# A change to a kernel

A Trainium2 kernel in raw Bass. Each change is traced through the code before it is run; then its result is given, and at the end why.

## The inputs

The reference program's inputs, by name, type and shape:

~~~text
L0_attn_x: float32 [16, 512, 256]
L0_attn_Wq: float32 [512, 256]
L0_attn_Wkv_down: float32 [64, 256]
L0_attn_Wk_up: float32 [512, 64]
L0_attn_Wv_up: float32 [512, 64]
L0_attn_Wo: float32 [256, 512]
L0_ffn_w_gate: float32 [704, 256]
L0_ffn_w_up: float32 [704, 256]
L0_ffn_w_down: float32 [256, 704]
~~~

## The kernel

This version passes the check below. Parts that the changes do not touch are left out, as marked.

~~~python
from contextlib import ExitStack
import concourse.bass as bass
from concourse import mybir
ALU = mybir.AluOpType
ACT = mybir.ActivationFunctionType
AX = mybir.AxisListType
F32 = mybir.dt.float32
F32R = mybir.dt.float32r
U32 = mybir.dt.uint32
P = 128
BLOCK = 16
EXPONENT = 0x7F800000
MAGIC = 1.5 * 2.0 ** 22
# ... lines 14 to 20 stand in the diff
    def plus(self, d):
        return At(self.c + d, self.k, self.i)
    def over(self, n):
        return At(self.c // n, self.k // n, self.i)
    def times(self, n, d=0):
        return At(self.c * n + d, self.k * n, self.i)
    def value(self):
        return self.c if self.i is None else self.i * self.k + self.c
    def n(self, per=1, add=0):
        return self.times(per, add).value()
    def any(self, per=1, add=0):
        return self.i is not None or self.c * per + add > 0
    def within(self, n):
        return self.i is not None or 0 <= self.c < n
def transformer_layer(nc, x, Wq, Wkv_down, Wk_up, Wv_up, Wo, w_gate, w_up, w_down, out):
    B, T, D = x.shape
    R = Wkv_down.shape[0]
    HD = Wq.shape[0]
    DH = 64
    H = HD // DH
    I = w_gate.shape[0]
    PAIRS = H // 2
    CH = T // P
    KD = D // P
    HALF = I // 2
    IB = [(a, min(P, HALF - a)) for a in range(0, HALF, P)]
    NB = len(IB)
    SLOTS = B * H
    assert R == DH == 64 and H == 2 * CH and T == 512 and KD == 2 and HALF % BLOCK == 0 and NB == 3
    assert B % 2 == 0 and B >= 6
    with ExitStack() as ctx:
        def sb(name, shape, dt=F32):
            return ctx.enter_context(nc.sbuf_tensor(name, shape, dt))
        def sem(name):
            return ctx.enter_context(nc.semaphore(name))
        x_in = sb("x_in", [P, 2, CH, D])
        acc = sb("acc", [P, 2, CH, D])
        xn = sb("xn", [P, 2, D])
        xq = sb("xq", [P, 2, D])
        xt_hi = sb("xt_hi", [P, 2, 2 * KD, T], F32R)
        xt_lo = sb("xt_lo", [P, 2, 2 * KD, T], F32R)
# ... lines 62 to 68 stand in the diff
        raw = sb("raw", [P, 2, T])
        inv_b = sb("inv_b", [R, 2, T])
        on = sb("on", [P, T])
        on_hi = sb("on_hi", [P, PAIRS, T], F32R)
        on_lo = sb("on_lo", [P, PAIRS, T], F32R)
        hid = sb("hid", [P, 2, HALF])
# ... lines 75 to 86 stand in the diff
        wd_lo = sb("wd_lo", [P, 2, NB, D], F32R)
        wqk_hi = sb("wqk_hi", [P, KD, H * R], F32R)
        wqk_lo = sb("wqk_lo", [P, KD, H * R], F32R)
        wov_hi = sb("wov_hi", [P, PAIRS, D], F32R)
        wov_lo = sb("wov_lo", [P, PAIRS, D], F32R)
# ... lines 92 to 98 left out
        stats = sb("stats", [P, 2, 6])
        mean_var = sb("mean_var", [P, 2, 2])
        rstd = sb("rstd", [P, 2, 2])
        minus_half = sb("minus_half", [P, 1])
# ... lines 103 to 105 left out
        NR = -(-I // P)
        gate_w = pflat[:, 0:NR * D].rearrange("p (n d) -> p n d", d=D)
# ... lines 108 to 113 left out
        up_w = aflat[:, 0:NR * D].rearrange("p (n d) -> p n d", d=D)
# ... lines 115 to 123 left out
        m0, m1, m2 = psum("m0"), psum("m1"), psum("m2")
        x_loaded = [[sem(f"x_loaded{b}{c}") for c in range(CH)] for b in range(2)]
        w_loaded = sem("w_loaded")
        f_loaded = sem("f_loaded")
# ... lines 128 to 138 stand in the diff
        xt_psum = sem("xt_psum")
        xt_hi_done = sem("xt_hi_done")
        xt_lo_done = sem("xt_lo_done")
        lat_psum = sem("lat_psum")
        lat_hi_done = sem("lat_hi_done")
        lat_lo_done = sem("lat_lo_done")
# ... lines 145 to 148 left out
        q_hi_done = sem("q_hi_done")
        q_lo_done = sem("q_lo_done")
# ... lines 151 to 162 left out
        inv_spread = sem("inv_spread")
        on_done = sem("on_done")
        on_hi_done = sem("on_hi_done")
        on_lo_done = sem("on_lo_done")
        gate_psum = sem("gate_psum")
        up_psum = sem("up_psum")
# ... lines 169 to 175 stand in the diff
        down_psum = sem("down_psum")
        down_taken = sem("down_taken")
        wov_psum = sem("wov_psum")
        out_done = sem("out_done")
        out_stored = [[sem(f"out_stored{b}{j}") for j in range(2)] for b in range(2)]
        def next_chunk(t):
            s = t.over(H)
            n = s.plus(1).times(CH, t.c % H)
            return n if t.c % H < CH and n.within(B * CH) else None
        def norm_chunk(t):
            return next_chunk(t.plus(1))
        def q_pair(t):
            m = t.plus(3).over(2)
            return m if t.c % 2 and m.within(B * PAIRS) else None
        def lat_seq(t):
            s = t.over(H).plus(1)
            return s if t.c % H == 4 and s.within(B) else None
# ... lines 193 to 195 left out
        def wov_half(t):
            s = t.over(H).plus(-1)
            m = s.times(2, t.c % H - 3)
            return m if t.c % H in (3, 4) and m.within(B * 2) else None
# ... lines 200 to 203 left out
        LEAD = [At(c) for c in range(-H - 1, 0)]
        TAIL = [At(SLOTS + c) for c in range(5)]
        def lead_slots(slot):
            for t in LEAD:
                slot(t)
# ... lines 209 to 218 left out
        def early_jobs():
            yield ("lat", None, P, KD * P, wl_hi[:, :, :].rearrange("p k c -> p (k c)"),
                   wl_lo[:, :, :].rearrange("p k c -> p (k c)"), 1.0)
            for k in range(KD):
                yield ("qk", k, P, H * R, wqk_hi[:, k, :], wqk_lo[:, k, :], DH ** -0.5)
            for m in range(0, PAIRS, 2):
                yield ("wo_t", m, P, 2 * D, wo_t[:, m:m + 2, :].rearrange("p a d -> p (a d)"), None, 1.0)
            for m in range(0, PAIRS, 2):
# ... lines 227 to 245 stand in the diff
        for n in range(KD):
            WQUANT += [(down_w[:, n, j * HALF:(j + 1) * HALF], P, HALF) for j in range(2)]
        block = ctx.enter_context(nc.Block())
# ... lines 249 to 254 stand in the diff
            for c in range(CH):
                load_x(At(0), c)
            full = (I // P) * P
            sp.dma_start(wq_w, Wq.rearrange("(n p) d -> p n d", p=P)).then_inc(w_loaded, 16)
# ... lines 259 to 262 left out
            for u in range(2):
                for dst, src in ((wk_bd, Wk_up), (wv_bd, Wv_up)):
                    sp.dma_start(dst[u * DH:(u + 1) * DH, :, u * R:(u + 1) * R],
                                 src.rearrange("(n u p) r -> u p n r", u=2, p=DH)[u]).then_inc(w_loaded, 16)
            for dst, src in ((gate_w, w_gate), (up_w, w_up)):
# ... lines 268 to 274 stand in the diff
                    sp.wait_ge(neg_done, u.n(1, 1))
                    sp.dma_start(q_lo[R:R + 1, u.c % H, :].bitcast(F32), neg_max[:, u.c % 2, :].bitcast(F32)).then_inc(neg_placed[u.c % 2], 16)
                u = t.plus(-3)
                if u.within(SLOTS):
                    sp.wait_ge(inv_stored, u.n(16, 16))
                    sp.dma_start(inv_b[:, u.c % 2, :], inv_rows[u.c % 2:u.c % 2 + 1, :].broadcast_to([R, T])).then_inc(inv_spread, 16)
                u = t.plus(-2)
                if u.within(SLOTS):
                    sp.wait_ge(raw_done, u.n(1, 1))
                    sp.dma_start(den[:, u.c % 2, :], raw[R:R + 1, u.c % 2, :]).then_inc(den_moved, 16)
                    sp.wait_ge(inv_done, u.n(1, 1))
                    sp.dma_start(inv_rows[u.c % 2].rearrange("(p j) -> p j", p=32), inv_den[:, u.c % 2, :]).then_inc(inv_stored, 16)
                m = wov_half(t)
                if m is not None:
                    s, j = m.over(2), m.c % 2
                    if t.i is None:
# ... lines 291 to 299 stand in the diff
                for j in range(2):
                    sp.wait_ge(out_stored[b][j], 16 * B // 2)
        @block.gpsimd
        def _(pool):
            pool.memset(pflat[:, NR * D + KD * I:NR * D + KD * I + 2 * PAIRS * P], 0.0).then_inc(zeroed, 1)
            pool.memset(ident[:, :], 0.0).then_inc(const_ready, 1)
            pool.memset(minus_half[:, :], -0.5).then_inc(const_ready, 1)
# ... lines 307 to 313 stand in the diff
                    pool.wait_ge(inv_spread, u.n(16, 16))
                    if m.any():
                        pool.wait_ge(on_hi_done, m.n())
# ... lines 317 to 333 stand in the diff
        def _(act):
            def jobs(numbers):
                for n in numbers:
                    _, _, rows, cols, hi, _, factor = JOBS[n]
                    act.wait_ge(w_psum, n + 1)
                    act.activation(hi, WBANKS[n % 4][0:rows, 0:cols], ACT.Copy, scale=factor).then_inc(w_hi_done, 1)
            def slot(t):
                def exp(kc):
                    if t.within(SLOTS):
                        act.wait_ge(st_psum, t.n(CH, kc + 1))
                        if t.any(CH, kc + 1 - 2 * CH):
                            act.wait_ge(pv_done, t.n(CH, kc + 1 - 2 * CH))
# ... lines 346 to 362 stand in the diff
                    act.activation(lat[:, s.c % 2, :], m1[:, :], ACT.Copy).then_inc(lat_hi_done, 1)
                    act.activation(lat1[0:R, s.c % 2, :], m1[0:R, :], ACT.Copy).then_inc(lat_hi_done, 1)
                m = q_pair(t)
                if m is not None:
                    act.wait_ge(q_psum, m.n(1, 1))
                    if m.any(2 * CH, 2 * CH - CH * H):
                        act.wait_ge(st_psum, m.n(2 * CH, 2 * CH - CH * H))
                    for u in range(2):
# ... lines 371 to 376 stand in the diff
                    act.wait_ge(xt_psum, n.n(1, 1))
                    act.activation(xt_hi[:, b, :, c * P:(c + 1) * P], m2[:, :].rearrange("p (k q) -> p k q", k=2 * KD),
                                   ACT.Copy).then_inc(xt_hi_done, 1)
                s = ltok_seq(t)
# ... lines 381 to 393 left out
                    act.activation(on_hi[:, m.c % PAIRS, :], on[:, :], ACT.Copy).then_inc(on_hi_done, 1)
                u = t.plus(-1)
                if u.within(SLOTS):
                    act.wait_ge(pv_done, u.n(CH, CH))
# ... lines 398 to 436 stand in the diff
                    if lo is not None:
                        dve.wait_ge(w_hi_done, n + 1)
                        dve.scalar_tensor_tensor(lo, WBANKS[n % 4][0:rows, 0:cols], factor, hi.bitcast(F32),
                                                 ALU.mult, ALU.subtract).then_inc(w_lo_done, 1)
            def max_rows(t, qc):
                u = t.plus(2)
                if u.within(SLOTS):
# ... lines 444 to 449 stand in the diff
                    if u.over(2).any(16):
                        dve.wait_ge(neg_placed[u.c % 2], u.over(2).n(16))
                    dve.tensor_scalar(neg_max[:, u.c % 2, :], m2[0:CH, 0:P], -1.0, None, ALU.mult).then_inc(neg_done, 1)
                if t.within(SLOTS):
                    h = hid[:, t.c % 2, :]
                    dve.wait_ge(tanh_done, t.n(1, 1))
                    dve.scalar_tensor_tensor(h, h, 1.0, m0[:, 0:HALF], ALU.add, ALU.mult).then_inc(silu_done, 1)
# ... lines 457 to 469 stand in the diff
                    s, c, j = u.over(H), u.c % H // 2, u.c % 2
# ... lines 471 to 478 stand in the diff
                            dve.wait_ge(out_stored[s.c % 2][c // 2], s.over(2).n(16))
# ... lines 480 to 490 stand in the diff
                    a = acc[:, s.c % 2, 2 * j:2 * j + 2, :].rearrange("p c d -> p (c d)")
# ... lines 492 to 515 stand in the diff
                    dve.tensor_tensor(lat_tok[:, s.c % 2, :, 0:R], m2[:, :].rearrange("p (c r) -> p c r", c=CH)[:, :, 0:R],
                                      lat_part[:, :, :], ALU.add).then_inc(ltok_done, 1)
                u = t.plus(-2)
                if u.within(SLOTS):
                    dve.wait_ge(den_moved, u.n(16, 16))
# ... lines 521 to 556 stand in the diff
            def limbs(dst, terms):
                ms = [m for lh, ll, rh, rl in terms for m in ((lh, rh), (lh, rl), (ll, rh))]
# ... lines 559 to 568 stand in the diff
                    if kind == "gu":
                        w, k, a, rows = index
                        for r in range(0, rows, P):
                            m = min(P, rows - r)
                            last = pe.transpose(bank[:, r:r + m], w[0:m, a + r // P, k * P:(k + 1) * P], ident[0:m, 0:m])
                    elif kind == "down":
                        a, w = index
                        for k in range(KD):
                            last = pe.transpose(bank[0:w, k * P:(k + 1) * P], down_w[:, k, a:a + w], ident[:, :])
                    elif kind == "lat":
                        for k in range(KD):
                            last = pe.transpose(bank[:, k * P:(k + 1) * P], latw[:, k * P:(k + 1) * P], ident[:, :])
# ... lines 581 to 604 left out
            def m2_free(t):
                if next_chunk(t) is not None:
                    pe.wait_ge(xt_hi_done, next_chunk(t).n(1, 1))
                    pe.wait_ge(xt_lo_done, next_chunk(t).n(1, 1))
# ... lines 609 to 619 stand in the diff
                u = t.plus(2)
                if u.within(SLOTS):
                    s, m = u.over(H), u.over(2)
# ... lines 623 to 630 left out
            def attend(t, kc):
                if t.within(SLOTS):
                    s, h = t.over(H), t.c % H
                    if kc == 0:
                        pe.wait_ge(q_lo_done, t.n(1, 1))
                        pe.wait_ge(neg_placed[t.c % 2], t.over(2).n(16, 16))
                    if t.any(CH, kc - 1):
                        pe.wait_ge(exp_done, t.n(CH, kc - 1))
                    keys = slice(kc * P, (kc + 1) * P)
                    pe.matmul(st[kc % 2][:, :], lat[:, s.c % 2, keys], q_hi[:, h, :], start=True, stop=False)
                    pe.matmul(st[kc % 2][:, :], lat1[:, s.c % 2, keys], q_lo[:, h, :], start=False, stop=True).then_inc(st_psum, 1)
                u = t.plus(-1)
                if u.within(SLOTS):
                    s = u.over(H)
                    if kc == 0:
                        if u.any():
                            pe.wait_ge(raw_done, u.n())
                        pe.wait_ge(ltok_done, s.n(1, 1))
                    pe.wait_ge(exp_done, u.n(CH, kc + 1))
                    pe.matmul(po[:, :], lat_tok[:, s.c % 2, kc, :], probs[:, u.c % 2, kc, :],
                              start=(kc == 0), stop=(kc == CH - 1)).then_inc(pv_done, 1)
            def slot(t):
                if t.within(SLOTS):
                    s, c, j = t.over(H), t.c % H // 2, t.c % 2
# ... lines 655 to 662 stand in the diff
                        cols = slice(off + j * HALF, off + (j + 1) * HALF)
                        limbs(dst[:, 0:HALF], [(xt_hi[:, b, KD + k, tok], xt_lo[:, b, KD + k, tok], wgu_hi[:, k, cols],
                                                wgu_lo[:, k, cols]) for k in range(KD)]).then_inc(done, 1)
                u = t.plus(1)
                if u.within(SLOTS):
                    m2_free(t.plus(-1))
                    pe.wait_ge(mx_taken, u.n(CH, CH))
                    pe.transpose(m2[0:CH, 0:P], row_max[:, u.c % 2, :], ident[:, :]).then_inc(mt_psum, 1)
# ... lines 671 to 683 stand in the diff
                attend(t, 1)
                query_scores(t, 2)
                query_scores(t, 3)
                if u.within(SLOTS):
                    if t.within(SLOTS):
                        pe.wait_ge(silu_done, t.n(1, 1))
                    else:
                        if u.any():
                            pe.wait_ge(down_taken, u.n())
                    pe.wait_ge(ht_lo_done, u.n(1, 1))
# ... lines 694 to 714 stand in the diff
                        pe.wait_ge(hid_done, t.n(1, 1))
                    else:
                        m1_free(t.plus(-1))
                        m1_free(t.plus(-2))
                if s is not None:
                    b = s.c % 2
                    pe.wait_ge(xt_lo_done, s.n(CH, CH))
                    limbs(m1[:, :], [(wl_hi[:, k, :], wl_lo[:, k, :], xt_hi[:, b, k, :], xt_lo[:, b, k, :])
                                     for k in range(KD)]).then_inc(lat_psum, 1)
                m = q_pair(t)
                if m is not None:
# ... lines 726 to 746 stand in the diff
                                                src[:, n.c % 2, k * P:(k + 1) * P], ident[:, :])
                    last.then_inc(xt_psum, 1)
                if s is not None:
                    pe.wait_ge(lat_lo_done, s.n(1, 1))
                    for c in range(CH):
                        last = pe.transpose(m2[:, c * P:(c + 1) * P], lat[:, s.c % 2, c * P:(c + 1) * P].bitcast(F32), ident[:, :])
# ... lines 753 to 764 stand in the diff
_INS = ['L0_attn_x', 'L0_attn_Wq', 'L0_attn_Wkv_down', 'L0_attn_Wk_up', 'L0_attn_Wv_up', 'L0_attn_Wo',
        'L0_ffn_w_gate', 'L0_ffn_w_up', 'L0_ffn_w_down']
def kernel(**inputs):
# ... lines 768 to 777 left out
    shape = inputs['L0_attn_x'].shape
# ... lines 779 to 781 left out
~~~

## The check

Each version is built for the chip and then run in the instruction-level simulator with its race detector on. The run must end, and the outputs must be finite and agree with the reference within bounds. A version can fail by a data race, a semaphore race, a deadlock, NaN or inf, wrong values, a read of memory that it has not written, or a refusal by the build. The simulator fills memory that was never written with NaN and refuses most reads of bytes that still belong to an earlier tile. The race detector takes semaphore waits and drains, with what follows from them, as order. Queue order serves between TensorE's matmuls and transposes, except in the row-tile case below; on another engine it does not order a compute instruction's write after an earlier compute instruction's read, whatever the distance. It also counts as data races, when nothing orders them, two engines on one PSUM bank and 32-partition quadrant, reads included; two matmuls from different row tiles of one tiling mode into one bank and quadrant; and two Pool instructions in which different Q7 cores both read or both write the same 16 partitions, the cores being counted from each operand's start partition. A wait on an engine's compute instruction covers its earlier compute instructions. Most reads of SBUF or PSUM bytes last written under another tensor's name are refused, padding included.

## Change 1, to the kernel above

~~~diff
--- before.py
+++ after.py
@@ -14,7 +14,8 @@
 LEAST_SCALE = 1e-12
 SHRINK = 1.0 + 2.0 ** -22
 LN_EPS = 1e-5
-QUANT_STEPS = 10
+SCALE_STEPS = 4
+ROUND_STEPS = 4
 class At:
     def __init__(self, c, k=0, i=None):
         self.c, self.k, self.i = c, k, i
@@ -62,7 +63,6 @@
         lat = sb("lat", [P, 2, T], F32R)
         lat1 = sb("lat1", [R + 1, 2, T], F32R)
         lat_tok = sb("lat_tok", [P, 2, CH, P])
-        lat_part = sb("lat_part", [P, CH, R])
         q_hi = sb("q_hi", [P, H, T], F32R)
         q_lo = sb("q_lo", [R + 1, H, T], F32R)
         probs = sb("probs", [P, 2, CH, T])
@@ -75,12 +75,12 @@
         hq = sb("hq", [P, 2, NB * P])
         ht_hi = sb("ht_hi", [P, 2, NB, P], F32R)
         ht_lo = sb("ht_lo", [P, 2, NB, P], F32R)
-        qa = sb("qa", [P, HALF])
-        qe = sb("qe", [P, HALF])
-        amax = sb("amax", [P, HALF // BLOCK])
-        scale = sb("scale", [P, HALF // BLOCK])
-        scale_up = sb("scale_up", [P, HALF // BLOCK])
-        inv_scale = sb("inv_scale", [P, HALF // BLOCK])
+        h_norm = sb("h_norm", [P, HALF])
+        x_norm = sb("x_norm", [P, D])
+        lat_part = x_norm[:, :].rearrange("p (c r) -> p c r", c=CH)
+        NBH, NBX = HALF // BLOCK, D // BLOCK
+        h_small = sb("h_small", [P, 2, 4, NBH])
+        x_small = sb("x_small", [P, 2, 4, NBX])
         wgu_hi = sb("wgu_hi", [P, KD, 2 * I], F32R)
         wgu_lo = sb("wgu_lo", [P, KD, 2 * I], F32R)
         wd_hi = sb("wd_hi", [P, 2, NB, D], F32R)
@@ -128,11 +128,17 @@
         ones_ready = sem("ones_ready")
         const_ready = sem("const_ready")
         zeroed = sem("zeroed")
-        w_step = sem("w_step")
+        w_scales = sem("w_scales")
+        w_norm_done = sem("w_norm_done")
+        w_round = sem("w_round")
+        wq_done = sem("wq_done")
         w_psum = sem("w_psum")
         w_hi_done = sem("w_hi_done")
         w_lo_done = sem("w_lo_done")
-        x_step = sem("x_step")
+        x_scales = sem("x_scales")
+        x_norm_done = sem("x_norm_done")
+        x_round = sem("x_round")
+        xq_done = sem("xq_done")
         stats_step = sem("stats_step")
         rstd_step = sem("rstd_step")
         xn_done = sem("xn_done")
@@ -169,7 +175,10 @@
         tanh_done = sem("tanh_done")
         silu_done = sem("silu_done")
         hid_done = sem("hid_done")
-        h_step = sem("h_step")
+        h_scales = sem("h_scales")
+        h_norm_done = sem("h_norm_done")
+        h_round = sem("h_round")
+        hq_done = sem("hq_done")
         ht_psum = sem("ht_psum")
         ht_hi_done = sem("ht_hi_done")
         ht_lo_done = sem("ht_lo_done")
@@ -227,19 +236,28 @@
                 yield ("ov", m, P, 2 * D, wov_hi[:, m:m + 2, :].rearrange("p a d -> p (a d)"),
                        wov_lo[:, m:m + 2, :].rearrange("p a d -> p (a d)"), 1.0)
         def late_jobs():
-            for k in range(KD):
-                for w, off in ((gate_w, 0), (up_w, I)):
-                    for n in range(0, NR, 4):
+            for w, off in ((gate_w, 0), (up_w, I)):
+                for n in range(0, NR, 4):
+                    for k in range(KD):
                         rows = min(4 * P, I - n * P)
                         a = off + n * P
                         yield ("gu", (w, k, n, rows), P, rows, wgu_hi[:, k, a:a + rows], wgu_lo[:, k, a:a + rows], 1.0)
             for j in range(2):
                 for n, (a, w) in enumerate(IB):
                     yield ("down", (j * HALF + a, w), w, D, wd_hi[0:w, j, n, :], wd_lo[0:w, j, n, :], 0.5)
+        def w_set(n):
+            return h_norm if n % 2 == 0 else on
         EARLY = list(early_jobs())
         JOBS = EARLY + list(late_jobs())
         WBANKS = [st[0], st[1], po, m0]
         LOWS = [sum(job[5] is not None for job in JOBS[:n]) for n in range(len(JOBS) + 1)]
+        def lead_work(t):
+            i = t.c + H + 1
+            quants = (min(2 * i, len(WQUANT)), min(2 * i + 2, len(WQUANT)))
+            ends = [0, 0, 0, 0, 1, 1, 1, 1, 1]
+            late = [0, 0, 0, 0, 4, 6, 8, 8, len(JOBS) - len(EARLY)]
+            last = [ends[n] * len(EARLY) + late[n] * ends[n] for n in range(H + 1)]
+            return range(*quants), range(last[i - 1] if i else 0, last[i])
         WQUANT = []
         for w in (gate_w, up_w):
             WQUANT += [(w[:, n, :], min(P, I - n * P), D) for n in range(NR)]
@@ -249,6 +267,8 @@
         @block.sync
         def _(sp):
             def load_x(s, c):
+                if s.i is None and s.c == 1 and c == 0:
+                    sp.wait_ge(w_psum, len(EARLY))
                 if s.i is None and s.c >= 2:
                     sp.wait_ge(down_taken, s.plus(-2).n(H, 2 * c + 1))
                 sp.dma_start(x_in[:, s.c % 2, c, :], x[s.value(), c * P:(c + 1) * P, :]).then_inc(x_loaded[s.c % 2][c], 16)
@@ -268,7 +288,6 @@
                 sp.dma_start(dst[:, 0:I // P, :], src[0:full, :].rearrange("(n p) d -> p n d", p=P)).then_inc(f_loaded, 16)
                 sp.dma_start(dst[0:I - full, I // P, :], src[full:I, :]).then_inc(f_loaded, 16)
             sp.dma_start(down_w, w_down.rearrange("(n p) i -> p n i", p=P)).then_inc(f_loaded, 16)
-            sp.wait_ge(w_psum, len(EARLY))
             def slot(t):
                 u = t.plus(1)
                 if u.within(SLOTS):
@@ -291,9 +310,9 @@
                         sp.wait_ge(out_done, m.n(1, 1))
                     sp.dma_start(out[s.value(), j * 2 * P:(j + 1) * 2 * P, :].rearrange("(c p) d -> p c d", p=P),
                                  acc[:, s.c % 2, 2 * j:2 * j + 2, :]).then_inc(out_stored[s.c % 2][j], 16)
-                s = t.over(H).plus(2)
-                if t.c % 2 and s.plus(-1).within(B - 1):
-                    load_x(s, t.c % H // 2)
+                s = t.plus(-2).over(H).plus(2)
+                if t.c % 2 == 0 and s.plus(-1).within(B - 1):
+                    load_x(s, (t.c - 2) % H // 2)
             lead_slots(slot)
             all_slots(sp, slot)
             for b in range(2):
@@ -307,7 +326,23 @@
             pool.wait_ge(const_ready, 2)
             pool.affine_select(out=ident[:, :], in_=ident[:, :], compare_op=ALU.not_equal, fill=1.0,
                                base=0, pattern=[[-1, P]], channel_multiplier=1).then_inc(const_ready, 1)
+            def blocks(ap):
+                return ap.rearrange("p (b e) -> p b e", e=BLOCK)
+            def times_blocks(dst, src, per_block):
+                rows, cols = src.shape
+                return pool.tensor_tensor(blocks(dst), blocks(src),
+                                          per_block.unsqueeze(2).broadcast_to([rows, cols // BLOCK, BLOCK]), ALU.mult)
             def slot(t):
+                if t.within(SLOTS):
+                    if t.any():
+                        pool.wait_ge(hq_done, t.n())
+                    pool.wait_ge(h_scales, t.n(SCALE_STEPS, SCALE_STEPS))
+                    times_blocks(h_norm[:, :], hid[:, t.c % 2, :], h_small[:, t.c % 2, 3, :]).then_inc(h_norm_done, 1)
+                n = norm_chunk(t)
+                if n is not None:
+                    pool.wait_ge(stats_step, n.n(4, 4))
+                    pool.tensor_tensor(rstd[:, n.c % 2, 1:2], rstd[:, n.c % 2, 0:1], minus_half[:, :],
+                                       ALU.pow).then_inc(rstd_step, 1)
                 u = t.plus(-3)
                 if u.within(SLOTS):
                     v, m = u.c % 2, u.over(2)
@@ -317,17 +352,38 @@
                     if m.any():
                         pool.wait_ge(on_lo_done, m.n())
                     pool.tensor_tensor(on[v * R:(v + 1) * R, :], raw[0:R, v, :], inv_b[:, v, :], ALU.mult).then_inc(on_done, 1)
-                    if v:
-                        pool.wait_ge(on_hi_done, m.n(1, 1))
-                        if m.over(PAIRS).any(2):
-                            pool.wait_ge(wov_psum, m.over(PAIRS).n(2))
-                        pool.tensor_tensor(on_lo[:, m.c % PAIRS, :], on[:, :], on_hi[:, m.c % PAIRS, :].bitcast(F32),
-                                           ALU.subtract).then_inc(on_lo_done, 1)
-                n = norm_chunk(t)
                 if n is not None:
-                    pool.wait_ge(stats_step, n.n(4, 4))
-                    pool.tensor_tensor(rstd[:, n.c % 2, 1:2], rstd[:, n.c % 2, 0:1], minus_half[:, :],
-                                       ALU.pow).then_inc(rstd_step, 1)
+                    if n.any():
+                        pool.wait_ge(xq_done, n.n())
+                    pool.wait_ge(x_scales, n.n(SCALE_STEPS, SCALE_STEPS))
+                    times_blocks(x_norm[:, :], xn[:, n.c % 2, :], x_small[:, n.c % 2, 3, :]).then_inc(x_norm_done, 1)
+                if t.within(SLOTS):
+                    pool.wait_ge(h_round, t.n(ROUND_STEPS, ROUND_STEPS))
+                    if t.any(1, -1):
+                        pool.wait_ge(ht_psum, t.n(1, -1))
+                    times_blocks(hq[:, t.c % 2, 0:HALF], h_norm[:, :], h_small[:, t.c % 2, 1, :]).then_inc(hq_done, 1)
+                if u.within(SLOTS) and u.c % 2:
+                    m = u.over(2)
+                    pool.wait_ge(on_hi_done, m.n(1, 1))
+                    if m.over(PAIRS).any(2):
+                        pool.wait_ge(wov_psum, m.over(PAIRS).n(2))
+                    pool.tensor_tensor(on_lo[:, m.c % PAIRS, :], on[:, :], on_hi[:, m.c % PAIRS, :].bitcast(F32),
+                                       ALU.subtract).then_inc(on_lo_done, 1)
+                if n is not None:
+                    pool.wait_ge(x_round, n.n(ROUND_STEPS, ROUND_STEPS))
+                    if n.any(1, -1):
+                        pool.wait_ge(xt_psum, n.n(1, -1))
+                    times_blocks(xq[:, n.c % 2, :], x_norm[:, :], x_small[:, n.c % 2, 1, :]).then_inc(xq_done, 1)
+                if t.i is None and t.c < 0:
+                    for q in lead_work(t)[0]:
+                        w, rows, cols = WQUANT[q]
+                        small = h_small[0:rows, q % 2, :, 0:cols // BLOCK]
+                        if q >= 2:
+                            pool.wait_ge(wq_done, q - 1)
+                        pool.wait_ge(w_scales, SCALE_STEPS * (q + 1))
+                        times_blocks(w_set(q)[0:rows, 0:cols], w[0:rows, :], small[:, 3, :]).then_inc(w_norm_done, 1)
+                        pool.wait_ge(w_round, ROUND_STEPS * (q + 1))
+                        times_blocks(w[0:rows, :], w_set(q)[0:rows, 0:cols], small[:, 1, :]).then_inc(wq_done, 1)
             lead_slots(slot)
             all_slots(pool, slot)
         @block.scalar
@@ -346,17 +402,16 @@
                         act.activation(probs[:, t.c % 2, kc, :], st[kc % 2][:, :], ACT.Exp).then_inc(exp_done, 1)
                 if t.within(SLOTS):
                     act.wait_ge(gate_psum, t.n(1, 1))
-                    if t.any(QUANT_STEPS, -QUANT_STEPS):
-                        act.wait_ge(h_step, t.n(QUANT_STEPS, -QUANT_STEPS))
+                    if t.any(1, -1):
+                        act.wait_ge(h_round, t.n(ROUND_STEPS, -ROUND_STEPS))
                     act.activation(hid[:, t.c % 2, :], m0[:, 0:HALF], ACT.Tanh, scale=0.5).then_inc(tanh_done, 1)
                 exp(0)
-                u = t.plus(-1)
+                u = t.plus(-2)
                 if u.within(SLOTS):
                     act.wait_ge(ht_psum, u.n(1, 1))
                     act.activation(ht_hi[:, u.c % 2, :, :], m2[:, 0:NB * P].rearrange("p (k q) -> p k q", k=NB),
                                    ACT.Copy).then_inc(ht_hi_done, 1)
                 exp(1)
-                exp(2)
                 s = lat_seq(t)
                 if s is not None:
                     act.wait_ge(lat_psum, s.n(1, 1))
@@ -371,6 +426,7 @@
                         for v in range(2):
                             act.activation(q_hi[v * R:(v + 1) * R, 2 * (m.c % PAIRS) + u, :], m1[u * R:(u + 1) * R, :],
                                            ACT.Copy).then_inc(q_hi_done, 1)
+                exp(2)
                 n = next_chunk(t)
                 if n is not None:
                     c, b = n.c % CH, n.over(CH).c % 2
@@ -398,39 +454,30 @@
                     if u.any(1, -1):
                         act.wait_ge(on_done, u.n(1, -1))
                     act.activation(raw[:, u.c % 2, :], po[:, :], ACT.Copy).then_inc(raw_done, 1)
-            jobs(range(len(EARLY)))
-            lead_slots(slot)
-            jobs(range(len(EARLY), len(JOBS)))
+            for t in LEAD:
+                jobs(lead_work(t)[1])
+                slot(t)
             all_slots(act, slot)
         @block.vector
         def _(dve):
-            def quantise(src, dst, rows, cols, step, done, least):
-                nb = cols // BLOCK
-                def blocks(ap):
-                    return ap.rearrange("p (b e) -> p b e", e=BLOCK)
-                def wide(ap):
-                    return ap.unsqueeze(2).broadcast_to([rows, nb, BLOCK])
-                a, e = qa[0:rows, 0:cols], qe[0:rows, 0:cols]
-                am, sc, su, inv = (v[0:rows, 0:nb] for v in (amax, scale, scale_up, inv_scale))
-                dve.tensor_reduce(am, blocks(src), AX.X, ALU.max, apply_absolute_value=True).then_inc(step, 1)
-                dve.wait_ge(step, done.n(1, 1))
-                dve.tensor_scalar(su, am, SHRINK / 6.0, SHRINK * least, ALU.mult, ALU.max).then_inc(step, 1)
-                dve.tensor_scalar(sc, am, 1.0 / 6.0, least, ALU.mult, ALU.max).then_inc(step, 1)
-                dve.wait_ge(step, done.n(1, 2))
-                dve.reciprocal(inv, su).then_inc(step, 1)
-                dve.wait_ge(step, done.n(1, 4))
-                dve.tensor_tensor(blocks(a), blocks(src), wide(inv), ALU.mult).then_inc(step, 1)
-                dve.wait_ge(step, done.n(1, 5))
+            def scales(src, small, step, done):
+                rows, cols = src.shape
+                b = src.rearrange("p (b e) -> p b e", e=BLOCK)
+                least = 2 * LEAST_SCALE if step is h_scales else LEAST_SCALE
+                dve.tensor_reduce(small[:, 0, :], b, AX.X, ALU.max, apply_absolute_value=True).then_inc(step, 1)
+                dve.wait_ge(step, done.n(SCALE_STEPS, 1))
+                dve.tensor_scalar(small[:, 2, :], small[:, 0, :], SHRINK / 6.0, SHRINK * least, ALU.mult, ALU.max).then_inc(step, 1)
+                dve.tensor_scalar(small[:, 1, :], small[:, 0, :], 1.0 / 6.0, least, ALU.mult, ALU.max).then_inc(step, 1)
+                dve.wait_ge(step, done.n(SCALE_STEPS, 2))
+                dve.reciprocal(small[:, 3, :], small[:, 2, :]).then_inc(step, 1)
+            def to_grid(a, e, step, done):
                 dve.tensor_scalar(e.bitcast(U32), a.bitcast(U32), EXPONENT, None, ALU.bitwise_and).then_inc(step, 1)
-                dve.wait_ge(step, done.n(1, 6))
+                dve.wait_ge(step, done.n(ROUND_STEPS, 1))
                 dve.tensor_scalar(e, e, 1.0, MAGIC, ALU.max, ALU.mult).then_inc(step, 1)
-                dve.wait_ge(step, done.n(1, 7))
+                dve.wait_ge(step, done.n(ROUND_STEPS, 2))
                 dve.tensor_tensor(a, a, e, ALU.add).then_inc(step, 1)
-                dve.wait_ge(step, done.n(1, 8))
+                dve.wait_ge(step, done.n(ROUND_STEPS, 3))
                 dve.tensor_tensor(a, a, e, ALU.subtract).then_inc(step, 1)
-                dve.wait_ge(step, done.n(1, 9))
-                dve.tensor_tensor(blocks(dst), blocks(a), wide(sc), ALU.mult).then_inc(step, 1)
-                dve.wait_ge(step, done.n(1, QUANT_STEPS))
             def jobs(numbers):
                 for n in numbers:
                     _, _, rows, cols, hi, lo, factor = JOBS[n]
@@ -444,6 +491,17 @@
                     dve.wait_ge(mx_psum, u.n(CH, qc + 1))
                     dve.tensor_reduce(row_max[:, u.c % 2, qc:qc + 1], mx[qc % 2][:, :], AX.X, ALU.max).then_inc(mx_taken, 1)
             def slot(t):
+                n = norm_chunk(t)
+                if n is not None:
+                    s, c, b = n.over(CH), n.c % CH, n.c % 2
+                    chunk = x_in[:, s.c % 2, c, :]
+                    dve.wait_ge(x_loaded[s.c % 2][c], s.over(2).n(16, 16))
+                    dve.bn_stats(stats[:, b, :], chunk).then_inc(stats_step, 1)
+                    dve.wait_ge(stats_step, n.n(4, 1))
+                    dve.memset(rstd[:, b, 0:1], LN_EPS).then_inc(stats_step, 1)
+                    dve.bn_aggr(mean_var[:, b, :], stats[:, b, :]).then_inc(stats_step, 1)
+                    dve.wait_ge(stats_step, n.n(4, 3))
+                    dve.tensor_tensor(rstd[:, b, 0:1], mean_var[:, b, 1:2], rstd[:, b, 0:1], ALU.add).then_inc(stats_step, 1)
                 u = t.plus(1)
                 if u.within(SLOTS):
                     dve.wait_ge(mt_psum, u.n(1, 1))
@@ -457,13 +515,27 @@
                     dve.wait_ge(up_psum, t.n(1, 1))
                     dve.wait_ge(silu_done, t.n(1, 1))
                     dve.tensor_tensor(h, h, m1[:, 0:HALF], ALU.mult).then_inc(hid_done, 1)
+                    dve.wait_ge(hid_done, t.n(1, 1))
+                    if t.any(1, -1):
+                        dve.wait_ge(hq_done, t.n(1, -1))
+                    scales(h, h_small[:, t.c % 2, :, :], h_scales, t)
                 max_rows(t, 0)
                 max_rows(t, 1)
-                u = t.plus(-1)
+                u = t.plus(-2)
                 if u.within(SLOTS):
                     dve.wait_ge(ht_hi_done, u.n(1, 1))
                     dve.tensor_tensor(ht_lo[:, u.c % 2, :, :], m2[:, 0:NB * P].rearrange("p (k q) -> p k q", k=NB),
                                       ht_hi[:, u.c % 2, :, :].bitcast(F32), ALU.subtract).then_inc(ht_lo_done, 1)
+                if n is not None:
+                    dve.wait_ge(rstd_step, n.n(1, 1))
+                    if n.any(1, -1):
+                        dve.wait_ge(xt_psum, n.n(1, -1))
+                    dve.tensor_scalar(xn[:, b, :], chunk, mean_var[:, b, 0:1], rstd[:, b, 1:2],
+                                      ALU.subtract, ALU.mult).then_inc(xn_done, 1)
+                    dve.wait_ge(xn_done, n.n(1, 1))
+                    if n.any(1, -1):
+                        dve.wait_ge(xq_done, n.n(1, -1))
+                    scales(xn[:, b, :], x_small[:, b, :, :], x_scales, n)
                 max_rows(t, 2)
                 max_rows(t, 3)
                 if u.within(SLOTS):
@@ -471,8 +543,7 @@
                     a = acc[:, s.c % 2, c, :]
                     dve.wait_ge(down_psum, u.n(1, 1))
                     if j:
-                        if u.any():
-                            dve.wait_ge(down_taken, u.n())
+                        dve.wait_ge(down_taken, u.n())
                         before = a
                     else:
                         if s.over(2).any(16):
@@ -480,11 +551,20 @@
                         before = x_in[:, s.c % 2, c, :]
                     dve.tensor_tensor(a, m0[:, 0:D], before, ALU.add).then_inc(down_taken, 1)
                 if t.within(SLOTS):
-                    dve.wait_ge(hid_done, t.n(1, 1))
-                    if t.any(1, -1):
-                        dve.wait_ge(ht_psum, t.n(1, -1))
-                    quantise(hid[:, t.c % 2, :], hq[:, t.c % 2, 0:HALF], P, HALF, h_step, t.times(QUANT_STEPS),
-                             2 * LEAST_SCALE)
+                    dve.wait_ge(h_norm_done, t.n(1, 1))
+                    to_grid(h_norm[:, :], hid[:, t.c % 2, :], h_round, t)
+                s = lat_seq(t)
+                if s is not None:
+                    dve.wait_ge(lat_hi_done, s.n(2, 1))
+                    low = lat[R:P, s.c % 2, :]
+                    dve.tensor_tensor(low, m1[R:P, :], low.bitcast(F32), ALU.subtract).then_inc(lat_lo_done, 1)
+                m = q_pair(t)
+                if m is not None:
+                    for v in range(2):
+                        h = 2 * (m.c % PAIRS) + v
+                        dve.wait_ge(q_hi_done, m.n(4, 2 * v + 2))
+                        dve.tensor_tensor(q_lo[0:R, h, :], m1[v * R:(v + 1) * R, :], q_hi[v * R:(v + 1) * R, h, :].bitcast(F32),
+                                          ALU.subtract).then_inc(q_lo_done, 1)
                 m = wov_half(t)
                 if m is not None:
                     s, j = m.over(2), m.c % 2
@@ -492,24 +572,12 @@
                     dve.wait_ge(wov_psum, m.n(1, 1))
                     dve.wait_ge(down_taken, s.n(H, H))
                     dve.tensor_tensor(a, m0[:, :], a, ALU.add).then_inc(out_done, 1)
-                s = lat_seq(t)
-                if s is not None:
-                    dve.wait_ge(lat_hi_done, s.n(2, 1))
-                    low = lat[R:P, s.c % 2, :]
-                    dve.tensor_tensor(low, m1[R:P, :], low.bitcast(F32), ALU.subtract).then_inc(lat_lo_done, 1)
-                m = q_pair(t)
+                m = next_chunk(t)
                 if m is not None:
-                    for u in range(2):
-                        h = 2 * (m.c % PAIRS) + u
-                        dve.wait_ge(q_hi_done, m.n(4, 2 * u + 2))
-                        dve.tensor_tensor(q_lo[0:R, h, :], m1[u * R:(u + 1) * R, :], q_hi[u * R:(u + 1) * R, h, :].bitcast(F32),
-                                          ALU.subtract).then_inc(q_lo_done, 1)
-                n = next_chunk(t)
-                if n is not None:
-                    c, b = n.c % CH, n.over(CH).c % 2
-                    dve.wait_ge(xt_hi_done, n.n(1, 1))
-                    dve.tensor_tensor(xt_lo[:, b, :, c * P:(c + 1) * P], m2[:, :].rearrange("p (k q) -> p k q", k=2 * KD),
-                                      xt_hi[:, b, :, c * P:(c + 1) * P].bitcast(F32), ALU.subtract).then_inc(xt_lo_done, 1)
+                    c, v = m.c % CH, m.over(CH).c % 2
+                    dve.wait_ge(xt_hi_done, m.n(1, 1))
+                    dve.tensor_tensor(xt_lo[:, v, :, c * P:(c + 1) * P], m2[:, :].rearrange("p (k q) -> p k q", k=2 * KD),
+                                      xt_hi[:, v, :, c * P:(c + 1) * P].bitcast(F32), ALU.subtract).then_inc(xt_lo_done, 1)
                 s = ltok_seq(t)
                 if s is not None:
                     dve.wait_ge(ltok_part, s.n(1, 1))
@@ -521,36 +589,34 @@
                     if u.any(16, -16):
                         dve.wait_ge(inv_stored, u.n(16, -16))
                     dve.reciprocal(inv_den[:, u.c % 2, :], den[:, u.c % 2, :]).then_inc(inv_done, 1)
-                n = norm_chunk(t)
                 if n is not None:
-                    s, c, b = n.over(CH), n.c % CH, n.c % 2
-                    chunk = x_in[:, s.c % 2, c, :]
-                    dve.wait_ge(x_loaded[s.c % 2][c], s.over(2).n(16, 16))
-                    if n.any(1, -1):
-                        dve.wait_ge(xt_psum, n.n(1, -1))
-                    dve.bn_stats(stats[:, b, :], chunk).then_inc(stats_step, 1)
-                    dve.wait_ge(stats_step, n.n(4, 1))
-                    dve.memset(rstd[:, b, 0:1], LN_EPS).then_inc(stats_step, 1)
-                    dve.bn_aggr(mean_var[:, b, :], stats[:, b, :]).then_inc(stats_step, 1)
-                    dve.wait_ge(stats_step, n.n(4, 3))
-                    dve.tensor_tensor(rstd[:, b, 0:1], mean_var[:, b, 1:2], rstd[:, b, 0:1], ALU.add).then_inc(stats_step, 1)
-                    dve.wait_ge(rstd_step, n.n(1, 1))
-                    dve.tensor_scalar(xn[:, b, :], chunk, mean_var[:, b, 0:1], rstd[:, b, 1:2],
-                                      ALU.subtract, ALU.mult).then_inc(xn_done, 1)
-                    dve.wait_ge(xn_done, n.n(1, 1))
-                    quantise(xn[:, b, :], xq[:, b, :], P, D, x_step, n.times(QUANT_STEPS), LEAST_SCALE)
+                    dve.wait_ge(x_norm_done, n.n(1, 1))
+                    to_grid(x_norm[:, :], xq[:, n.c % 2, :], x_round, n)
+            def weight_scales(q):
+                w, rows, cols = WQUANT[q]
+                if q >= 2:
+                    dve.wait_ge(wq_done, q - 1)
+                scales(w[0:rows, :], h_small[0:rows, q % 2, :, 0:cols // BLOCK], w_scales, At(q))
             dve.memset(lat1[R:R + 1, :, :].bitcast(F32), 1.0).then_inc(ones_ready, 1)
             dve.memset(hq[:, :, HALF:NB * P], 0.0).then_inc(ones_ready, 1)
             dve.memset(wd_hi[:, :, NB - 1, :].bitcast(F32), 0.0).then_inc(ones_ready, 1)
             dve.memset(wd_lo[:, :, NB - 1, :].bitcast(F32), 0.0).then_inc(ones_ready, 1)
-            jobs(range(len(EARLY)))
-            dve.wait_ge(w_psum, len(EARLY))
-            dve.memset(lat_tok[:, :, :, R:P], 1.0).then_inc(ones_ready, 1)
-            lead_slots(slot)
-            dve.wait_ge(f_loaded, 16 * 5)
-            for n, (w, rows, cols) in enumerate(WQUANT):
-                quantise(w[0:rows, :], w[0:rows, :], rows, cols, w_step, At(n * QUANT_STEPS), LEAST_SCALE)
-            jobs(range(len(EARLY), len(JOBS)))
+            for t in LEAD:
+                quants, js = lead_work(t)
+                jobs(js)
+                if 0 in js:
+                    dve.wait_ge(w_psum, len(EARLY))
+                    dve.memset(lat_tok[:, :, :, R:P], 1.0).then_inc(ones_ready, 1)
+                slot(t)
+                for q in quants:
+                    if q == 0:
+                        dve.wait_ge(f_loaded, 16 * 5)
+                        weight_scales(0)
+                    if q + 1 < len(WQUANT):
+                        weight_scales(q + 1)
+                    w, rows, cols = WQUANT[q]
+                    dve.wait_ge(w_norm_done, q + 1)
+                    to_grid(w_set(q)[0:rows, 0:cols], hid[0:rows, q % 2, 0:cols], w_round, At(q))
             all_slots(dve, slot)
         @block.tensor
         def _(pe):
@@ -559,10 +625,22 @@
                 for n, (a, b) in enumerate(ms):
                     last = pe.matmul(dst, a, b, start=(n == 0), stop=(n == len(ms) - 1))
                 return last
+            QUANTS = {}
+            for n, job in enumerate(JOBS):
+                if job[0] == "gu":
+                    w, _, a, rows = job[1]
+                    QUANTS[n] = (NR if w is up_w else 0) + a + -(-rows // P)
+                elif job[0] == "down":
+                    QUANTS[n] = len(WQUANT)
             def jobs(numbers):
                 for n in numbers:
                     kind, index = JOBS[n][:2]
                     bank = WBANKS[n % 4]
+                    if n == 0:
+                        pe.wait_ge(const_ready, 3)
+                        pe.wait_ge(w_loaded, 16 * 8)
+                    if n in QUANTS:
+                        pe.wait_ge(wq_done, QUANTS[n])
                     if n >= 4:
                         pe.wait_ge(w_hi_done, n - 3)
                         pe.wait_ge(w_lo_done, LOWS[n - 3])
@@ -609,11 +687,9 @@
                 elif ltok_seq(t) is not None:
                     pe.wait_ge(ltok_part, ltok_seq(t).n(1, 1))
                     pe.wait_ge(ltok_done, ltok_seq(t).n(1, 1))
-                elif t.plus(-1).within(SLOTS):
-                    if t.any():
-                        pe.wait_ge(ht_hi_done, t.n())
-                    if t.any():
-                        pe.wait_ge(ht_lo_done, t.n())
+                elif t.plus(-2).within(SLOTS):
+                    pe.wait_ge(ht_hi_done, t.n(1, -1))
+                    pe.wait_ge(ht_lo_done, t.n(1, -1))
                 elif t.plus(1).within(SLOTS):
                     pe.wait_ge(neg_done, t.n(1, 2))
             def query_scores(t, qc):
@@ -655,8 +731,8 @@
                     b, tok = s.c % 2, slice(c * P, (c + 1) * P)
                     if wov_half(t.plus(-1)) is not None:
                         pe.wait_ge(out_done, wov_half(t.plus(-1)).n(1, 1))
-                    if t.any(1, -1):
-                        pe.wait_ge(down_taken, t.n(1, -1))
+                    if t.any(1, -2):
+                        pe.wait_ge(down_taken, t.n(1, -2))
                     for dst, off, done in ((m0, 0, gate_psum), (m1, I, up_psum)):
                         if off:
                             m1_free(t.plus(-1))
@@ -671,13 +747,13 @@
                 query_scores(t, 0)
                 query_scores(t, 1)
                 attend(t, 0)
-                u = t.plus(-1)
+                u = t.plus(-2)
                 if u.within(SLOTS):
                     if t.plus(1).within(SLOTS):
                         pe.wait_ge(neg_done, t.n(1, 2))
                     else:
                         m2_free(t.plus(-1))
-                    pe.wait_ge(h_step, u.n(QUANT_STEPS, QUANT_STEPS))
+                    pe.wait_ge(hq_done, u.n(1, 1))
                     for k in range(NB):
                         last = pe.transpose(m2[:, k * P:(k + 1) * P], hq[:, u.c % 2, k * P:(k + 1) * P], ident[:, :])
                     last.then_inc(ht_psum, 1)
@@ -694,21 +770,6 @@
                     b, j = u.c % 2, u.c % 2
                     limbs(m0[:, 0:D], [(ht_hi[:, b, k, :], ht_lo[:, b, k, :], wd_hi[:, j, k, :], wd_lo[:, j, k, :])
                                        for k in range(NB)]).then_inc(down_psum, 1)
-                attend(t, 2)
-                m = wov_half(t)
-                if m is not None:
-                    if (At(SLOTS) if t.c >= SLOTS and t.i is None else t).any():
-                        pe.wait_ge(down_taken, (At(SLOTS) if t.c >= SLOTS and t.i is None else t).n())
-                    if m.any():
-                        pe.wait_ge(out_done, m.n())
-                    s = m.over(2)
-                    pe.wait_ge(on_hi_done, s.n(PAIRS, PAIRS))
-                    pe.wait_ge(on_lo_done, s.n(PAIRS, PAIRS))
-                    for c in range(2):
-                        tok = slice((2 * (m.c % 2) + c) * P, (2 * (m.c % 2) + c + 1) * P)
-                        last = limbs(m0[:, c * D:(c + 1) * D], [(on_hi[:, p, tok], on_lo[:, p, tok], wov_hi[:, p, :], wov_lo[:, p, :])
-                                                                for p in range(PAIRS)])
-                    last.then_inc(wov_psum, 1)
                 s = lat_seq(t)
                 if s is not None or q_pair(t) is not None:
                     if t.within(SLOTS):
@@ -726,21 +787,37 @@
                     b, cols = m.over(PAIRS).c % 2, slice(m.c % PAIRS * P, (m.c % PAIRS + 1) * P)
                     limbs(m1[:, :], [(wqk_hi[:, k, cols], wqk_lo[:, k, cols], xt_hi[:, b, k, :], xt_lo[:, b, k, :])
                                      for k in range(KD)]).then_inc(q_psum, 1)
+                attend(t, 2)
+                m = wov_half(t)
+                if m is not None:
+                    if t.within(SLOTS):
+                        pe.wait_ge(down_taken, t.n(1, -1))
+                    else:
+                        pe.wait_ge(down_taken, SLOTS)
+                    if m.any():
+                        pe.wait_ge(out_done, m.n())
+                    s = m.over(2)
+                    pe.wait_ge(on_hi_done, s.n(PAIRS, PAIRS))
+                    pe.wait_ge(on_lo_done, s.n(PAIRS, PAIRS))
+                    for c in range(2):
+                        tok = slice((2 * (m.c % 2) + c) * P, (2 * (m.c % 2) + c + 1) * P)
+                        last = limbs(m0[:, c * D:(c + 1) * D], [(on_hi[:, p, tok], on_lo[:, p, tok], wov_hi[:, p, :], wov_lo[:, p, :])
+                                                                for p in range(PAIRS)])
+                    last.then_inc(wov_psum, 1)
                 n = next_chunk(t)
                 s = ltok_seq(t)
                 if n is not None or s is not None:
-                    if t.plus(-1).within(SLOTS):
-                        if t.any():
-                            pe.wait_ge(ht_hi_done, t.n())
-                        if t.any():
-                            pe.wait_ge(ht_lo_done, t.n())
+                    if t.plus(-2).within(SLOTS):
+                        pe.wait_ge(ht_hi_done, t.n(1, -1))
+                        pe.wait_ge(ht_lo_done, t.n(1, -1))
                     elif t.plus(1).within(SLOTS):
                         pe.wait_ge(neg_done, t.n(1, 2))
                     else:
                         m2_free(t.plus(-1))
                         m2_free(t.plus(-2))
                 if n is not None:
-                    pe.wait_ge(x_step, n.n(QUANT_STEPS, QUANT_STEPS))
+                    pe.wait_ge(xn_done, n.n(1, 1))
+                    pe.wait_ge(xq_done, n.n(1, 1))
                     for v, src in enumerate((xn, xq)):
                         for k in range(KD):
                             last = pe.transpose(m2[:, (v * KD + k) * P:(v * KD + k + 1) * P],
@@ -753,12 +830,11 @@
                     last.then_inc(ltok_psum, 1)
                 attend(t, 3)
             pe.wait_ge(const_ready, 3)
-            pe.wait_ge(w_loaded, 16 * 8)
-            jobs(range(len(EARLY)))
-            pe.wait_ge(ones_ready, 5)
-            lead_slots(slot)
-            pe.wait_ge(w_step, QUANT_STEPS * len(WQUANT))
-            jobs(range(len(EARLY), len(JOBS)))
+            for t in LEAD:
+                jobs(lead_work(t)[1])
+                if t.c == -4:
+                    pe.wait_ge(ones_ready, 5)
+                slot(t)
             pe.wait_ge(w_hi_done, len(JOBS))
             pe.wait_ge(w_lo_done, LOWS[-1])
             all_slots(pe, slot)
~~~

### Trace

1. Hunks in order.
- `QUANT_STEPS` gives way to `SCALE_STEPS`, `ROUND_STEPS` = 4.
- `lat_part` becomes a view of the new `x_norm` [P, 256]; `h_norm`, `h_small`, `x_small` replace `qa`, `qe` and the scale tensors.
- `w_step`, `x_step`, `h_step` each split into scales, norm_done, round and done semaphores.
- `late_jobs` reordered; `w_set` alternates `h_norm` and `on`; `lead_work` spreads quants and jobs over the lead slots.
- SP: `w_psum` wait moves into `load_x`; loads shift by one slot.
- Pool: gains `times_blocks` on `hid`, `xn`, `hq`, `xq` and the weights.
- ACT: `hid` wait on `h_round`; `ht_hi` uses `t-2`; `exp(2)` moves; jobs interleave with lead slots.
- DVE: `quantise` splits into `scales` and `to_grid`; stats move to the slot top; weight quants interleave.
- PE: `wq_done` waits per job; down path uses `t-2`; the wov block moves later.

2. Sizes. CH=4, H=8, D=256, NB=3, so HALF is 272 to 384, I is 544 to 768, NR is 5 or 6, and `WQUANT` has 14 or 16 entries. LEAD is c=-9..-1, i=c+9. `last` = [0,0,0,0,E+4,E+6,E+8,E+8,all], with E=`len(EARLY)`. Early jobs now run at i=4, c=-5. Late jobs: 2 weights × 2 values of n × 2 k = 8 "gu", then 6 "down".

3. Lead slot contents. `next_chunk(t)`: s=t//8, chunk (s+1)·4+t%8 for t%8<4. At t=-8..-5 this gives chunks 0..3; `norm_chunk` runs one slot earlier, t=-9..-6. `lat_seq` fires at t=-4 (s=0); `q_pair` at odd t with m=(t+3)//2≥0, so from t=-3. All users of the early weights come after c=-5. `ones_ready` reaches 5 at c=-5 on DVE, and PE waits for it at c=-4. No cycle among these.

4. Weight quant handshake. DVE at i=0: `weight_scales(0)`, `weight_scales(1)`, waits `w_norm_done`≥1, rounds q=0; then q=1 calls `weight_scales(2)`, waiting `wq_done`≥1. Pool q=0: waits `w_scales`≥4, normalises, waits `w_round`≥4, gives `wq_done`=1. DVE goes on, Pool q=1 needs `w_scales`≥8, met. For q=13, `weight_scales(14)` waits `wq_done`≥13, which Pool gives after `w_round`≥52 from q=12, already issued. Jobs at c=-5: gate n=0 needs 4 quants, n=4 needs NR≤6; 8 are done by i=3. At i=5, up n=0 needs NR+4≤10, done by i=4. At i=6, 2·NR≤12, done by i=5. Down jobs at i=8 need all, done by i=7. The chain advances.

5. PSUM banks of jobs against slots: can a job overwrite `st`, `po` or `m0` that a slot uses? In the printed lines, lead slots before c=0 use `m1`, `m2` and `mx`; `attend`, gate and wov need `within(SLOTS)` or m≥0. PE waits `w_hi_done`≥`len(JOBS)` and `w_lo_done` before `all_slots`. Closed by those two waits, provided `mx` is separate; its allocation is left out.

6. The moved SP wait. `load_x(At(1),0)` occurs where (t-2)//8=-1 and t even: t=-6, c=0. It waits `w_psum`≥E, given by PE at c=-5. Does PE c=-5 need later SP work? Apart from the `load_x` calls, SP's lead DMAs begin at u=t+1≥0, t=-1. No cycle. Loads for chunks 1..3 follow on the same sequencer after the wait.

7. Weight staging aliases. `up_w` lives in `aflat`, `gate_w` in `pflat`; their definitions are left out. Late jobs finish on PE before slot 0 in queue order, and first writes to `probs` and `acc` follow PE semaphores of slot 0 onward. `lat_tok` memset still waits `w_psum`≥E.

8. `h_small`, `h_norm`, `hid`, `on` handed from weights to slot 0. Pool's last weight instruction gives `wq_done`=len(WQUANT); PE's down jobs wait for it; `gate_psum`=1 follows; ACT writes `hid`, DVE `scales` after `hid_done`, Pool `h_norm` after `h_scales`. Everything descends from that wait. Within the quants, `hid[q%2]` as scratch and `w_set(q)` are reused at q+2: Pool waits `wq_done`≥q-1, DVE's `weight_scales(q)` waits the same and writes `h_small` slot q%2 last read by quant q-2. `on` is [P,512], cols ≤384 fits. NBH≥17 covers 16 blocks.

9. `hid` steady state. ACT at t=2 waits `h_round`≥4, the end of `to_grid` for t=0, which used `hid[0]` as `e` after `h_norm_done`. Ordered. Pool `h_norm` write at t waits `hq_done`≥t, its last reader. `hq` write at t=2 waits `ht_psum`≥1, the transposes of u=0 issued in PE slot 2, which need `hq_done`≥1 from Pool slot 0. No cycle. `scales` at t=2 waits `hq_done`≥1. Slot 1 of `small` is read by Pool after `h_round`, which comes later on DVE and covers it.

10. `xq` as scratch. `to_grid(x_norm, xq[n%2])` writes `xq` on DVE. Earlier readers: PE transposes of n-2, covered by DVE's `xt_psum`≥n-1 wait earlier in the slot; Pool's write of n-2, covered by `xq_done`≥n-1. `rstd[:,b,0:1]` memset at n: Pool's read at n-2 was waited through `rstd_step`. `mean_var` write at n against the read at n-2: `xn_done` was waited. These close.

11. The alias `lat_part` = `x_norm`. Same tensor name, so the name rule is met; 4×64=256 fits. Who writes `lat_part`? `ltok_part` is incremented in left-out ACT lines 381 to 393, and `ltok_seq` is left out; it follows `lat_lo_done`, so t%8≥4. Does the write follow the last use of `x_norm`, Pool's `xq` product for chunk 3 (t=-6)? PE's `xt_psum`=4 waited `xq_done`≥4, then `ltok_psum` follows in PE order. Ordered if the writer waits on `ltok_psum`. Reverse: Pool writes `x_norm` for n=4 at t=-1 after `x_scales`≥20, from DVE slot -1, before the ltok add of that slot. DVE's read of `lat_part` gives `ltok_done`. If ltok is at t%8 = 4, 5 or 6, that read precedes the `x_scales` increment on DVE and is covered; ACT's write was waited through `ltok_part`. At t%8=7 it would race; the `elif` in `m2_free` only shows it is not a `next_chunk` slot, and the deciding line is left out.

12. PE `m0` order in slot t: gate waits `down_taken`≥t-2 (u=t-3 of previous slot); down waits `silu_done`; wov waits `down_taken`≥t-1, the down of this slot (u=t-2 gives count t-1). In the tail, t=SLOTS+1 is the last down; wov at SLOTS+3 waits SLOTS. At t=SLOTS, down follows `down_taken`≥u; consistent. DVE `out_done` at t%8=3 needs `down_taken`≥8(s+1): slot 8s+11 has count 8s+10. Met. `m1`: ACT lat copy now before `exp(2)`, PE lat before `attend(t,2)`; matching orders.

13. `x_in` reload. Load of s, chunk c at t=8(s-2)+2+2c needs down u=8(s-2)+2c, which runs in slot u+2=t. In slots outside the loop (`s.i` None) an explicit wait guards it from `s.c`≥2 on. In loop slots (`s.i` set) the order comes from SP's own waits: `inv_done`≥t-1 at slot t is given late in DVE slot t, after the down add. Covered. Norm of chunk 0 of s runs at t=8(s-1)-1, later than its load.

14. Pool operands. All in SBUF from partition 0; `mult` with a broadcast fp32 operand. Core mapping equals partitions for the new instructions; `on[R:]` is unchanged, and weight use of `on` is ordered by step 8. ACT/DVE on `m2`: DVE follows `ht_hi_done`. SBUF growth is small: about 0.5 KiB net down after removing `qe` and `lat_part`.

15. Weighing. No fault follows from printed lines. The riskiest access is Pool's write of `x_norm` over `lat_part`, closed by `pool.wait_ge(x_scales, ...)` if the ltok slot precedes t%8=7. A hidden race or cycle in `m2_free` order remains possible. A pass is forecast.

Verdict before the run: it passes the check (chance of passing: 62 in 100).

### Result

The version failed with a data race.

~~~text
RaceCondition: Serialization hazard (Pool instruction with Q7 core 4 writing SBUF partitions 64-79 then Pool instruction with Q7 core 0 writing SBUF partitions 64-79): the earlier instruction is Pool instruction #75 and engine Pool is only synchronized with Pool instructions through #74 when the current instruction issues; two Q7 cores both reading, or both writing, the same 16 SBUF partitions at the same time can corrupt data and hang the Pool engine (seen on trn2 hardware). Make the Pool engine wait for the earlier instruction's completion before it issues the current one.
Earlier instruction:
I-817 :  PL TensorTensor wait:S[h_scales]>=20 out=[dt.float32@h_norm_set:[[352, 128], [1, 352]]] in=[dt.float32@hid_set:[[704, 128], [1, 352]], dt.float32@h_small_set+66:[[176, 128], [1, 22], [0, 16]]] op=AluOpType.mult  update:S[h_norm_done]++1
Current instruction:
I-819 :  PL TensorTensor wait:S[inv_spread]>=32 out=[dt.float32@on_set+32768:[[512, 64], [1, 512]]] in=[dt.float32@raw_set+512:[[1024, 64], [1, 512]], dt.float32@inv_b_set+512:[[1024, 64], [1, 512]]] op=AluOpType.mult  update:S[on_done]++1
~~~

## Trying a fix

I-817 is Pool's `h_norm` product at t=4 (`h_scales`>=20): its output starts at partition 0, so core 4 writes 64-79. I-819 is the `on` product for u=1, v=1 (`inv_spread`>=32): its output starts at 64, so core 0 writes 64-79. Nothing between them waits for #75. Change 1 put `times_blocks(h_norm...)` and, where n exists, the `rstd` power ahead of that product. At t=SLOTS the previous slot's `hq` product is the open one. The same slip stands behind it: the `x_norm` or `hq` product now follows without waiting for `on_done`. Step 14 passed over this pairing. A repair must make Pool wait for its newest full-width instruction before an odd `on` product, and for that product afterwards; both waits belong beside it, keeping the new order.

~~~diff
--- before.py
+++ after.py
@@ -352,5 +352,14 @@
                     if m.any():
                         pool.wait_ge(on_lo_done, m.n())
+                    if v:
+                        if n is not None:
+                            pool.wait_ge(rstd_step, n.n(1, 1))
+                        elif t.within(SLOTS):
+                            pool.wait_ge(h_norm_done, t.n(1, 1))
+                        else:
+                            pool.wait_ge(hq_done, SLOTS)
                     pool.tensor_tensor(on[v * R:(v + 1) * R, :], raw[0:R, v, :], inv_b[:, v, :], ALU.mult).then_inc(on_done, 1)
+                    if v:
+                        pool.wait_ge(on_done, u.n(1, 1))
                 if n is not None:
                     if n.any():
~~~

The wait in front names the newest full-width Pool instruction in each case and so covers all earlier ones; at t=SLOTS+2 the existing `on_lo_done` wait covers `on_lo`. The wait behind covers the next product. Every awaited count comes from an instruction Pool has already issued, so no cycle or unreachable count arises. Even `on` products start at partition 0 and match. What remains is a fault hidden so far, above all the `lat_part` view of `x_norm`, whose writer is left out. Chance of passing: 77 in 100.

The patched version passed the check.

The pass confirms the completion waits on both sides of the odd `on` product. It does not show each wait to be needed, and the patched version was not run on a chip. The patch cures the fault; it gives up the cores' overlap around that product. "names the newest full-width Pool instruction in each case" is false at t=SLOTS+2, where `on_lo` is newer. Moving the odd product just before `on_lo`, behind an `hq_done` wait, could be another place; that was not run.

## Why change 1 failed

The check's text gives the rule: different Q7 cores must not both write, or both read, the same 16 partitions unordered, whatever the tensor.

Before the change, `on_lo_done` covered the earlier `on_lo` write; DVE's `rstd_step` wait, `neg_done` and SP's `inv_spread` DMA covered `rstd`. `on_lo` followed directly, behind `on_hi_done`.

The message reports corruption and hangs seen on trn2. The Trainium skill, GPSIMD Engine Reference, agrees that consecutive Pool instructions are no barrier.

The trace in hindsight. Step 14 stopped short at "Core mapping equals partitions for the new instructions; `on[R:]` is unchanged". Both statements are true, but the step took them to mean that the unchanged instruction stays safe, though its Pool neighbours were new. The product's own waits are `inv_spread` and, only where `m.any()` holds, `on_hi_done` and `on_lo_done`; here m=0, so `inv_spread` stands alone. SP issues that DMA after `neg_done`, which DVE raises before that slot's `scales`, so it does not cover that slot's `h_norm_done`.

Steps 8 to 10 followed shared bytes only, never shared partitions. Their counts hold, as does the 0.5 KiB of step 14 (4192 bytes removed, 3648 added at HALF=352). The `lat_part` alias that step 15 ranked riskiest stands in the patched version, which passed. Step 15's "No fault follows from printed lines" was false, since every line of this pair and of its waits is printed.

To carry over. When instructions are added to the Pool queue, find every Pool operand that starts at a partition other than 0, old lines included. Check that a completion wait, Pool's own or one reached through other engines, or an explicit drain separates it from each Pool instruction before or after it in which a different Q7 core reads the same 16 partitions that it reads, or writes the same 16 that it writes, whatever the tensor.
